# A change to a kernel

A Trainium2 kernel in raw Bass. Each change is traced through the code before it is run; then its result is given, and at the end why.

## The inputs

From the reference program:

~~~python
kernel_name = 'mk_vit_tower_d1_tok_img768_r4_e442e7'
~~~

The reference program's inputs, by name, type and shape:

~~~text
x: float32 [64, 3, 224, 224]
L0_tok_W: float32 [192, 768]
L0_tok_b: float32 [192]
L0_attn_qkv_w: float32 [576, 192]
L0_attn_qkv_b: float32 [576]
L0_attn_ln_g: float32 [192]
L0_attn_ln_b: float32 [192]
L0_ffn_W1: float32 [8, 768, 192]
L0_ffn_b1: float32 [8, 768]
L0_ffn_W2: float32 [8, 192, 768]
L0_ffn_b2: float32 [8, 192]
L0_ffn_Wr1: float32 [192, 192]
L0_ffn_br1: float32 [192]
L0_ffn_Wr2: float32 [8, 192]
L0_ffn_br2: float32 [8]
~~~

## The kernel

This version passes the check below. Parts that the changes do not touch are left out, as marked.

~~~python
from contextlib import ExitStack
import concourse.bass as bass
from concourse import mybir
F32 = mybir.dt.float32
F16 = mybir.dt.float16
BF16 = mybir.dt.bfloat16
U32 = mybir.dt.uint32
I32 = mybir.dt.int32
U16 = mybir.dt.uint16
ALU = mybir.AluOpType
ACT = mybir.ActivationFunctionType
AX = mybir.AxisListType
P = 128
IMAGES = 64
TOKENS = 196
DIM = 192
HI = DIM - P
PATCH_DIM = 768
PCH = PATCH_DIM // P
HEADS = 12
HEAD_DIM = 16
HG = 4
GROUPS = HEADS // HG
ROWS = 2 * HEAD_DIM
HALF = TOKENS // 2
PAIR = 2
PAIRS = IMAGES // PAIR
COLS = PAIR * TOKENS
TILES = PAIR * 2
STEPS = GROUPS * PAIR
ALL_STEPS = PAIRS * STEPS
BETA = 0.2
EPS = 1e-5
SCALE = HEAD_DIM ** -0.5
PW = TOKENS + 2
BLOCKS = 3
PARTS = 3 * ROWS
STACK = PARTS + 2 * HG
MAX_SCALE = 64.0
W_SCALE = 2.0 ** 10
# ... lines 41 to 47 stand in the diff
HIDDEN = 768
FCH = HIDDEN // P
GT = 256
GTILES = GT // P
ROWS_ALL = IMAGES * TOKENS
FGROUPS = ROWS_ALL // GT
T = 512
TJ = T // P
NT = (2 * ROWS_ALL + EXPERTS * (T - 1)) // T
FULL = (2 * ROWS_ALL - EXPERTS * (T - 1) + T - 1) // T
CAP = ROWS_ALL
XROW = 2 * DIM
TAIL = 8
ROW = XROW + 16
PART = HIDDEN // 2
PCHUNKS = FCH // 2
W1_COLS = 5 * PART
W2_COLS = PCHUNKS * DIM
BIAS_COLS = DIM // 2
PACK = W1_COLS + 2 * W2_COLS + BIAS_COLS
LAG = 2
DEEP = 3
MID = 4
MID_PS = 3
RING = 8
SELECT = EXPERTS
# ... lines 74 to 77 left out
def wait(eng, sem, value):
    if not isinstance(value, int) or value > 0:
        eng.wait_ge(sem, value)
class Step:
    def __init__(self, body, kk, ahead):
        k = kk + ahead
        self.s = body * BODY_STEPS + k
        self.pair = body * BODY_PAIRS + k // STEPS
        self.there = not isinstance(body, int) or 0 <= self.s < ALL_STEPS
        self.q = (k // STEPS) % 2
        self.odd = k % 2
        self.group = k % GROUPS
        self.image = (k // GROUPS) % PAIR
        self.first = k % STEPS == 0
        self.before = body + (k // STEPS) // 2
class Pair:
    def __init__(self, body, kk, ahead):
        k = kk // STEPS + ahead
        self.u = body * BODY_PAIRS + k
        self.there = not isinstance(body, int) or 0 <= self.u < PAIRS
        self.q = k % 2
        self.before = body + k // 2
# ... lines 100 to 111 left out
        self.before = sb("before", [P, P], BF16)
        self.ident16 = sb("ident16", [P, P], F16)
def run_bodies(eng, step):
    for kk in range(-FILL, 0):
        step(0, kk)
    for body in range(2):
        for kk in range(BODY_STEPS):
            step(body, kk)
    with eng.Fori(2, BODIES - 2) as body:
        for kk in range(BODY_STEPS):
            step(body, kk)
    for kk in range(BODY_STEPS):
        step(BODIES - 2, kk)
    for kk in range(BODY_STEPS + DRAIN):
        step(BODIES - 1, kk)
def attention_phase(nc, x_t, w_tok, w_qk_a, w_qk_b, w_v_a, w_v_b, b_tok, b_qk, b_v, ln_cols, row_consts, ident_in,
# ... lines 128 to 130 left out
    with ctx:
# ... lines 132 to 137 left out
        wtok = sb("wtok", [P, PCH, DIM])
        wtok_h = sb("wtok_h", [P, PCH, DIM], F16)
        wtok_l = sb("wtok_l", [P, PCH, DIM], F16)
# ... lines 141 to 162 left out
        minus_half = sb("minus_half", [HALF, TILES])
        one_eps = sb("one_eps", [HALF, TILES])
        eps_sq = sb("eps_sq", [HALF, TILES])
        spacer = sb("spacer", [HALF, 1])
        x_buf = [sb(f"x_buf{i}", [P, PCH, COLS]) for i in range(2)]
        x_hi = sb("x_hi", [P, PCH, COLS], F16)
        x_lo = sb("x_lo", [P, PCH, COLS], F16)
        h_buf = sb("h_buf", [HALF, TILES, DIM])
        stats = sb("stats", [HALF, TILES, 6])
        meanvar = sb("meanvar", [HALF, TILES, 2])
        var_eps = [sb(f"var_eps{i}", [HALF, TILES]) for i in range(2)]
        rstd = sb("rstd", [HALF, TILES])
        centred = sb("centred", [HALF, TILES, DIM])
        xn = sb("xn", [HALF, TILES, 2, P])
# ... lines 177 to 188 left out
        v_buf = [sb(f"v_buf{i}", [HALF, TILES, HEADS, 32]) for i in range(2)]
# ... lines 190 to 194 left out
        att = [sb(f"att{i}", [HALF, TILES, DIM]) for i in range(2)]
        blank = sb("blank", [P, ROW], U16)
        eps_n = sb("eps_n", [HALF, TILES])
        minus_one = sb("minus_one", [HALF, TILES])
        h_in = sb("h_in", [HALF, TILES, DIM])
        stats_n = sb("stats_n", [HALF, TILES, 6])
        meanvar_n = sb("meanvar_n", [HALF, TILES, 2])
        var_n = sb("var_n", [HALF, TILES])
        rstd_n = sb("rstd_n", [HALF, TILES])
        shift_n = sb("shift_n", [HALF, TILES])
        xn_n = sb("xn_n", [HALF, TILES, DIM])
        row = [sb(f"row{i}", [HALF, TILES, XROW], F16) for i in range(2)]
# ... lines 207 to 241 left out
        xt_a_ready = sem("xt_a_ready")
        xt_b_ready = sem("xt_b_ready")
        x_high = sem("x_high")
        x_split = sem("x_split")
# ... lines 246 to 283 left out
        xn_n_ready = sem("xn_n_ready")
# ... lines 285 to 322 left out
        def _(sp):
# ... lines 324 to 353 left out
            def store_y(pr):
                if pr.there:
                    sp.wait_ge(y_ready, pr.u + 1)
                    sp.dma_start(rows(total_rows, pr), att[pr.q][:]).then_inc(y_stored[pr.q], 16)
# ... lines 358 to 403 left out
            def step(body, kk):
                k = kk % STEPS
# ... lines 406 to 416 left out
                        for low in range(2):
                            stack(Pair(0, 0, 0), low, g)
                    store_h(Pair(0, 0, 1))
                elif kk < 0:
                    return
                elif k == 0:
                    load_x(Pair(body, kk, 3))
                    load_h(Pair(body, kk, -1))
                elif k == 1:
                    if kk == 1 and not (isinstance(body, int) and body == 0):
                        store_part(body - 1)
                    elif kk == BODY_STEPS + 1:
                        store_part(body)
                    store_parts(Pair(body, kk, 1), 0)
                elif k == 2:
                    store_parts(Pair(body, kk, 1), 1)
                    for g in range(2):
                        for low in range(2):
                            stack(Pair(body, kk, 1), low, g)
                elif k == 3:
                    for low in range(2):
                        stack(Pair(body, kk, 1), low, 2)
# ... lines 439 to 444 stand in the diff
                if kk == 10 and isinstance(body, int) and body == 1:
                    store_biases()
                if kk in (2, 4):
                    load_part(body, kk // 2 - 1)
            run_bodies(sp, step)
            for i in range(2):
                sp.wait_ge(y_stored[i], 16 * PAIRS // 2)
                sp.wait_ge(row_stored[i], 16 * PAIRS // 2)
            sp.wait_ge(pack_stored, 16 * 3 * BODIES)
            sp.wait_ge(bias_stored, 16 * (2 * EXPERTS + 2))
            sp.wait_ge(blanked, 16 * EXPERTS)
            sp.wait_ge(small_in, 16 * len(SMALL))
            sp.wait_ge(wr1_split, WR1_OPS)
            sp.wait_ge(before_set, 1)
        @block.tensor
        def _(pe):
            pe.wait_ge(wtok_split, 2)
            def project_patches(pr, half, c, chunks=range(PCH)):
                if pr.there:
                    if c == 0 and chunks[0] == 0:
                        if isinstance(pr.u, int) and pr.u == 1 and half == 0:
                            pe.wait_ge(xt_a_ready, 1)
                        else:
                            wait(pe, padded_ready, BLOCKS * (pr.u - 1) + (3, 2)[half])
                    tile = 2 * half + c
                    pe.wait_ge(x_lo_ready[half], 2 * pr.u + c + 1)
                    tokens = slice(tile * HALF, (tile + 1) * HALF)
                    out = p_bank[half][0:HALF, c * DIM:(c + 1) * DIM]
                    for f in chunks:
                        nc.tensor.matmul(out, x_hi[:, f, tokens], wtok_h[:, f, :], start=(f == 0), stop=False)
# ... lines 475 to 481 stand in the diff
                    wait(pe, v_ready, PAIR * (pr.u - 1) + n + 1)
                elif n < 4:
                    pe.wait_ge((xt_a_ready, xt_b_ready)[n - 2], pr.u + 1)
                else:
                    pe.wait_ge(padded_ready, BLOCKS * pr.u + n - 3)
                return p_bank[n % 2], p_ready[n % 2]
            def transpose_xn(pr, n):
                if pr.there:
                    if n == 0:
                        pe.wait_ge(xn_ready, pr.u + 1)
                    bank, ready = claim(pr, n)
                    for c in range(TILES):
                        last = nc.tensor.transpose(bank[:, c * HALF:(c + 1) * HALF], xn[:, c, n, :],
                                                   ident[0:HALF, 0:HALF])
                    last.then_inc(ready, 1)
            def project_qk(pr, i):
                if pr.there:
                    if i == 0:
                        pe.wait_ge(x_split, 4 * (pr.u + 1))
                    bank, ready = claim(pr, 2 + i)
                    if i == 0 and isinstance(pr.u, int) and pr.u == 0:
                        pe.wait_ge(h_ready, 3)
# ... lines 504 to 509 left out
            def project_v(pr, im, tiles):
                if pr.there and tiles[0] == 0:
# ... lines 512 to 517 left out
                if pr.there:
                    for c in tiles:
# ... lines 520 to 526 left out
                        last = nc.tensor.matmul(out, x_b[:, tokens], wv_bl[:], start=False, stop=True)
                    if c == 1:
                        last.then_inc(p_ready[im], 1)
            def transpose_back(st):
                if st.there:
# ... lines 532 to 534 left out
                    for u in range(2):
                        last = nc.tensor.transpose(m_bank[0:HALF, u * P:(u + 1) * P],
                                                   mixed[st.odd][:, u * HALF:(u + 1) * HALF], ident[:])
                    last.then_inc(back_ready, 1)
# ... lines 539 to 541 left out
            def scores(st, heads):
                if st.there:
                    if st.image == 0 and heads[0] == 0:
                        pe.wait_ge(q_stacked[st.group], (st.pair + 1) * STACKED)
                        pe.wait_ge(k_stacked[st.group], (st.pair + 1) * STACKED)
                    for hh in heads:
                        head = HG * st.group + hh
                        wait(pe, max_ready, HG * st.s + hh - 1)
                        for u in range(2):
                            last = nc.tensor.matmul(s_bank[hh % 2][0:HALF, u, 0:TOKENS],
# ... lines 552 to 554 left out
                        last.then_inc(s_ready, 1)
            def scores_less_max(st, heads):
                if st.there:
                    if heads[0] == 0:
                        pe.wait_ge(max_rows_ready, st.s + 1)
                    for hh in heads:
                        head = HG * st.group + hh
                        wait(pe, probs_ready, HG * st.s + hh - 1)
                        for v in range(2):
                            out = t_bank[hh % 2][0:HALF, v, 0:TOKENS]
                            last = nc.tensor.matmul(out, k_stack[st.q][:, head, head_cols(st, v)],
                                                    q_stack[st.q][:, head, head_cols(st)], start=True, stop=True)
                        last.then_inc(t_ready, 1)
            def mix(st):
                if st.there:
                    pe.wait_ge(probs_ready, HG * (st.s + 1))
                    if st.first:
                        pe.wait_ge(v_ready, PAIR * (st.pair + 1))
                    wait(pe, mixed_ready, st.s)
                    for v in range(2):
                        for hh in range(HG):
                            last = nc.tensor.matmul(o_bank[32 * hh:32 * hh + 32, 0:TOKENS],
                                                    v_buf[st.q][:, 2 * st.image + v, HG * st.group + hh, :],
                                                    probs[st.odd][:, hh, v, :], start=(v == 0), stop=(v == 1))
                    last.then_inc(o_ready, 1)
            def transpose_max(st):
                if st.there:
                    pe.wait_ge(max_parts_ready, st.s + 1)
                    wait(pe, att_ready, st.s - 2)
                    for u in range(2):
                        last = nc.tensor.transpose(max_tr[:, u, 0:HALF], max_parts[st.odd][:, u, :],
                                                   ident16[0:HALF, 0:HALF])
# ... lines 587 to 604 stand in the diff
                    transpose_xn(Pair(body, kk, 2), 0)
                    transpose_xn(Pair(body, kk, 2), 1)
                elif k == 5:
                    for i in range(BLOCKS):
                        project_qk(Pair(body, kk, 2), i)
            def fill_pipeline():
                first, second = Pair(0, 0, 0), Pair(0, 0, 1)
                for half in range(2):
                    for c in range(2):
                        project_patches(first, half, c)
                pe.wait_ge(weights_in, 16 * len(LOADS))
                pe.wait_ge(consts_set, CONSTS)
                transpose_xn(first, 0)
                transpose_xn(first, 1)
                for c in range(2):
                    project_patches(second, 0, c)
                for i in range(BLOCKS):
                    project_qk(first, i)
                for c in range(2):
                    project_patches(second, 1, c)
                project_v(first, 0, (0, 1))
                project_v(first, 1, (0, 1))
                transpose_xn(second, 0)
# ... lines 628 to 631 left out
            def step(body, kk):
                if kk == -FILL:
                    fill_pipeline()
                scores(Step(body, kk, LOOK), (0, 1))
                mix(Step(body, kk, -1))
                transpose_back(Step(body, kk, -2))
                scores_less_max(Step(body, kk, 0), (0, 1))
                scores(Step(body, kk, LOOK), (2, 3))
                if kk >= 0:
                    between_heads(body, kk)
                scores_less_max(Step(body, kk, 0), (2, 3))
                transpose_max(Step(body, kk, 1))
# ... lines 644 to 647 left out
        def _(dve):
# ... lines 649 to 732 left out
            def statistics_n(pr):
                if pr.there:
                    dve.wait_ge(y_ready, pr.u + 1)
                    for c in range(TILES):
                        nc.vector.bn_stats(stats_n[:, c, :], att[pr.q][:, c, :]).then_inc(stats_n_ready, 1)
                    dve.wait_ge(stats_n_ready, TILES * (pr.u + 1))
                    wait(dve, shift_n_ready, pr.u)
                    wait(dve, var_n_ready, pr.u)
                    nc.vector.memset(spacer[:], 0.0)
                    for c in range(TILES):
                        nc.vector.bn_aggr(meanvar_n[:, c, :], stats_n[:, c, :]).then_inc(meanvar_n_ready, 1)
            def row_maxima(st, heads):
                if st.there:
                    for hh in heads:
                        dve.wait_ge(s_ready, HG * st.s + hh + 1)
                        nc.vector.reduce_max(row_max[st.odd][:, :, hh:hh + 1], s_bank[hh % 2][0:HALF, :, 0:TOKENS],
                                             AX.X).then_inc(max_ready, 1)
            def split_maxima(st):
                if st.there:
                    dve.wait_ge(max_ready, HG * (st.s + 1))
                    wait(dve, max_tr_ready, st.s - 1)
                    parts = max_parts[st.odd][:, :, PARTS:STACK].rearrange("p u (h r) -> p u h r", h=HG)
                    nc.vector.tensor_scalar(parts[:, :, :, 0], row_max[st.odd][:], 1.0 / MAX_SCALE, None, ALU.mult
                                            ).then_inc(max_hi_ready, 1)
                    dve.wait_ge(max_hi_ready, st.s + 1)
                    nc.vector.scalar_tensor_tensor(parts[:, :, :, 1], row_max[st.odd][:], 1.0 / MAX_SCALE,
                                                   parts[:, :, :, 0], ALU.mult, ALU.subtract
                                                   ).then_inc(max_parts_ready, 1)
            def normalise(st):
                if st.there:
                    dve.wait_ge(back_ready, st.s + 1)
# ... lines 764 to 770 stand in the diff
                    out = att[st.q][:, 2 * st.image:2 * st.image + 2, st.group * width:(st.group + 1) * width]
                    nc.vector.tensor_tensor(out.rearrange("p u (h d) -> p u h d", h=HG),
                                            back_tr[:, :, :, 0:HEAD_DIM],
                                            recip[:].to_broadcast([HALF, 2, HG, HEAD_DIM]), ALU.mult
                                            ).then_inc(att_ready, 1)
            def take_h(pr, half):
                if pr.there:
                    dve.wait_ge(p_ready[half], patch_uses(pr.u, half))
                    if half == 0:
                        wait(dve, h_stored, 16 * pr.u)
                        wait(dve, xn_ready, pr.u)
                    h2 = h_buf[:, 2 * half:2 * half + 2, :]
                    nc.vector.scalar_tensor_tensor(
                        h2, p_bank[half][0:HALF, 0:2 * DIM].rearrange("p (c e) -> p c e", c=2), 1.0 / W_SCALE,
                        btok[:].unsqueeze(1).to_broadcast([HALF, 2, DIM]), ALU.mult, ALU.add).then_inc(h_ready, 1)
            def statistics(pr, half):
                if pr.there:
                    dve.wait_ge(h_ready, 2 * pr.u + half + 1)
                    for c in (2 * half, 2 * half + 1):
                        nc.vector.bn_stats(stats[:, c, :], h_buf[:, c, :]).then_inc(stats_ready, 1)
                    if half == 1:
                        dve.wait_ge(stats_ready, TILES * (pr.u + 1))
                        wait(dve, rstd_ready, pr.u)
                        nc.vector.memset(spacer[:], 0.0)
                        for c in range(TILES):
                            nc.vector.bn_aggr(meanvar[:, c, :], stats[:, c, :]).then_inc(meanvar_ready, 1)
# ... lines 797 to 808 left out
            def take_v(pr, im):
                if pr.there:
                    if im == 0:
                        wait(dve, o_ready, STEPS * (pr.u - 1))
# ... lines 813 to 824 left out
            def take_low_plain(pr):
                if pr.there:
                    wait(dve, t_ready, HG * STEPS * (pr.u - 1))
# ... lines 828 to 832 left out
            def take_low_tilde(pr):
                if pr.there:
                    wait(dve, t_ready, HG * STEPS * (pr.u - 1))
                    dve.wait_ge(tilde_hi_ready, pr.u + 1)
                    for stacked in q_stacked + k_stacked:
                        wait(dve, stacked, STACKED * pr.u)
                    nc.vector.scalar_tensor_tensor(qk_lo[:, 1], tilde[:], tilde_scale[:, 0:1], qk_hi[:, 1], ALU.mult,
                                                   ALU.subtract).then_inc(tilde_lo_ready, 1)
            def fill_pipeline():
                first, second = Pair(0, 0, 0), Pair(0, 0, 1)
                for half in range(2):
                    take_h(first, half)
                    statistics(first, half)
                take_xt_a(first)
                split_low(first)
                for half in range(2):
                    take_h(second, half)
                    statistics(second, half)
                add_tilde(first)
                take_v(first, 0)
                take_v(first, 1)
                take_low_plain(first)
                take_low_tilde(first)
                take_xt_a(second)
                split_low(second)
                set_up_rows()
            def step(body, kk):
                k = kk % STEPS
# ... lines 861 to 879 stand in the diff
                    if k == 0:
                        add_tilde(Pair(body, kk, 1))
# ... lines 882 to 891 stand in the diff
                        low_part(body)
                    if kk == 4 and isinstance(body, int) and body == 1:
                        split_biases()
                    if kk == 10 and isinstance(body, int) and body == 0:
                        prepare_router()
            run_bodies(dve, step)
        @block.scalar
        def _(act):
            def high_patches(pr, tile):
                if pr.there:
                    if tile == 0:
                        act.wait_ge(x_in[pr.q], 16 * (pr.before + 1))
                    if not isinstance(pr.u, int) or pr.u > 0:
                        act.wait_ge(p_ready[tile // 2], patch_uses(pr.u - 1, tile // 2))
                    cols = slice(tile * HALF, (tile + 1) * HALF)
                    nc.scalar.copy(x_hi[:, :, cols], x_buf[pr.q][:, :, cols]).then_inc(x_hi_ready, 1)
            for tile in range(TILES):
                high_patches(Pair(0, 0, 0), tile)
            act.wait_ge(weights_in, 16 * len(LOADS))
            for i in range(2):
                if i == 1:
                    for tile in range(TILES):
                        high_patches(Pair(0, 0, 1), tile)
# ... lines 915 to 941 left out
            def take_xt_b(pr):
                if pr.there:
                    act.wait_ge(p_ready[1], USES[1] * pr.u + 2)
                    wait(act, x_split, 4 * pr.u)
                    nc.scalar.activation(xt_b[:], p_bank[1][:, 0:COLS], ACT.Identity, bias=lnc[:, 3:4],
                                         scale=lnc[:, 2:3]).then_inc(xt_b_ready, 1)
# ... lines 948 to 953 left out
            def take_qk(pr, i):
                if pr.there:
                    b = i % 2
                    if i == 0:
                        wait(act, tilde_ready, pr.u)
                        wait(act, plain_lo_ready, pr.u)
                    act.wait_ge(p_ready[b], qk_uses(pr.u, i))
                    out = padded[:, PAIR * i:PAIR * (i + 1), 1:TOKENS + 1]
                    src = p_bank[b][:, 0:COLS].rearrange("p (i n) -> p i n", i=PAIR)
                    nc.scalar.activation(out, src, ACT.Identity, bias=bqk_scaled[:, i:i + 1],
                                         scale=plain_scale[:, 0:1]).then_inc(padded_ready, 1)
            def take_high_plain(pr):
                if pr.there:
                    wait(act, t_ready, HG * STEPS * (pr.u - 1))
                    act.wait_ge(padded_ready, BLOCKS * (pr.u + 1))
                    for stacked in q_stacked + k_stacked:
                        wait(act, stacked, STACKED * pr.u)
                    nc.scalar.copy(qk_hi[:, 0], padded[:, :, 1:TOKENS + 1]).then_inc(plain_hi_ready, 1)
            def take_high_tilde(pr):
                if pr.there:
                    wait(act, t_ready, HG * STEPS * (pr.u - 1))
                    act.wait_ge(tilde_ready, pr.u + 1)
                    wait(act, tilde_lo_ready, pr.u)
                    for stacked in q_stacked + k_stacked:
# ... lines 978 to 994 stand in the diff
                if which == 0:
                    act.wait_ge(stage_in, 16 * 6 * body + 16 * 6)
                    wait(act, pack_stored, 16 * 3 * body)
                    for i in range(3):
                        nc.scalar.activation(W1_PACK[:, i], stage[i][:], ACT.Identity, scale=W_SCALE
                                             ).then_inc(w_hi_ready, 1)
                else:
                    nc.scalar.copy(pack[:, W1_COLS:W1_COLS + W2_COLS], stage_2[:]).then_inc(w_hi_ready, 1)
            def fill_pipeline():
                for u in range(2):
                    pr = Pair(0, 0, u)
                    take_xt_b(pr)
                    split_high(pr)
                    for i in range(BLOCKS):
                        take_qk(pr, i)
                    if u == 0:
                        take_high_plain(pr)
                        take_high_tilde(pr)
            def step(body, kk):
                k = kk % STEPS
                if kk == -FILL:
# ... lines 1016 to 1029 stand in the diff
                    high_patches(Pair(body, kk, 3), 0)
# ... lines 1031 to 1046 stand in the diff
            def inverse_deviation(pr):
                if pr.there:
                    pool.wait_ge(meanvar_ready, TILES * (pr.u + 1))
                    wait(pool, rstd_ready, pr.u)
                    nc.gpsimd.tensor_tensor(var_eps[0][:], meanvar[:, :, 1], one_eps[:], ALU.mult
                                            ).then_inc(var_ready, 1)
                    pool.wait_ge(var_ready, 2 * pr.u + 1)
                    nc.gpsimd.tensor_tensor(var_eps[1][:], var_eps[0][:], eps_sq[:], ALU.add).then_inc(var_ready, 1)
                    pool.wait_ge(var_ready, 2 * pr.u + 2)
                    wait(pool, xn_ready, pr.u)
                    nc.gpsimd.tensor_tensor(rstd[:], var_eps[1][:], minus_half[:], ALU.pow).then_inc(rstd_ready, 1)
            def layernorm(pr):
                if pr.there:
                    pool.wait_ge(h_ready, 2 * (pr.u + 1))
                    nc.gpsimd.tensor_tensor(centred[:], h_buf[:], meanvar[:, :, 0:1].to_broadcast([HALF, TILES, DIM]),
                                            ALU.subtract).then_inc(centred_ready, 1)
                    wait(pool, xt_b_ready, pr.u)
                    pool.wait_ge(rstd_ready, pr.u + 1)
                    pool.wait_ge(centred_ready, pr.u + 1)
                    for n, f0, c0, nf in ((0, 0, 0, P), (1, P, 0, HI), (1, P, HI, HI)):
                        ins = nc.gpsimd.tensor_tensor(xn[:, :, n, c0:c0 + nf], centred[:, :, f0:f0 + nf],
                                                      rstd[:].unsqueeze(2).to_broadcast([HALF, TILES, nf]), ALU.mult)
                    ins.then_inc(xn_ready, 1)
            def split_patches(pr, tiles):
                if pr.there:
                    for tile in tiles:
                        cols = slice(tile * HALF, (tile + 1) * HALF)
                        pool.wait_ge(x_hi_ready, TILES * pr.u + tile + 1)
                        nc.gpsimd.tensor_tensor(x_lo[:, :, cols], x_buf[pr.q][:, :, cols], x_hi[:, :, cols],
                                                ALU.subtract).then_inc(x_lo_ready[tile // 2], 1)
            def add_beside(pr):
                if pr.there:
                    pool.wait_ge(padded_ready, BLOCKS * (pr.u + 1))
                    wait(pool, tilde_ready, pr.u)
                    nc.gpsimd.tensor_tensor(beside[:], padded[:, :, 0:TOKENS], padded[:, :, 2:PW], ALU.add
                                            ).then_inc(beside_ready, 1)
            def sum_rows(pr):
                if pr.there:
                    pool.wait_ge(att_ready, (pr.u + 1) * STEPS)
                    pool.wait_ge(h_loaded, 16 * (pr.u + 1))
                    nc.gpsimd.tensor_tensor(att[pr.q][:], att[pr.q][:], h_in[:], ALU.add).then_inc(y_ready, 1)
            def inverse_deviation_n(pr):
                if pr.there:
# ... lines 1090 to 1096 stand in the diff
                    pool.wait_ge(product_n_ready, pr.u + 1)
                    nc.gpsimd.tensor_tensor(shift_n[:], shift_n[:], minus_one[:], ALU.mult).then_inc(shift_n_ready, 1)
            def low_rows(pr):
                if pr.there:
                    pool.wait_ge(row_hi_ready, pr.u + 1)
                    wait(pool, row_stored[pr.q], 16 * pr.before)
                    nc.gpsimd.tensor_tensor(row[pr.q][:, :, DIM:XROW], xn_n[:], row[pr.q][:, :, 0:DIM], ALU.subtract
                                            ).then_inc(row_lo_ready, 1)
            def low_part(body):
                pool.wait_ge(w_hi_ready, 4 * body + 4)
                nc.gpsimd.tensor_tensor(pack[:, W1_COLS + W2_COLS:], stage_2[:], pack[:, W1_COLS:W1_COLS + W2_COLS],
                                        ALU.subtract).then_inc(part_ready, 1)
            def step(body, kk):
                k = kk % STEPS
                if kk == -FILL:
                    first, second = Pair(0, 0, 0), Pair(0, 0, 1)
                    split_patches(first, (0, 1, 2, 3))
                    split_patches(second, (0, 1))
                    pool.wait_ge(consts_set, CONSTS)
                    inverse_deviation(first)
                    layernorm(first)
                    split_patches(second, (2, 3))
                    add_beside(first)
                    inverse_deviation(second)
                    layernorm(second)
                    pool.wait_ge(setup_n, 4)
                    nc.gpsimd.affine_select(router.before[:], router.ones[:], [[1, P]], ALU.is_gt, 0.0, base=0,
                                            channel_multiplier=-1).then_inc(before_set, 1)
                if k == 0:
                    add_beside(Pair(body, kk, 1))
                    if Pair(body, kk, 1).there:
                        pool.wait_ge(tilde_ready, Pair(body, kk, 1).u + 1)
                    split_patches(Pair(body, kk, 2), (3,))
                elif k == 1:
# ... lines 1131 to 1146 stand in the diff
def expert_phase(nc, packed, slots, total_rows, split_rows, router, out):
    ctx = ExitStack()
    with ctx:
        def sb(name, shape, dt=F32):
            return ctx.enter_context(nc.sbuf_tensor(name, shape, dt))
        def ps(name, shape, dt=F32):
            return ctx.enter_context(nc.psum_tensor(name, shape, dt))
        def sem(name):
            return ctx.enter_context(nc.semaphore(name))
        three = sb("three", [P, P], BF16)
        ids, first_slot, carry = router.ids, router.first_slot, router.carry
        row = [sb(f"row_r{i}", [P, GTILES, ROW], F16) for i in range(RING)]
        xt = [sb(f"xt2{i}", [P, 3, GT], F16) for i in range(2)]
        rh = [sb(f"rh{i}", [P, 2, GT]) for i in range(2)]
        score = sb("score", [P, GTILES, EXPERTS])
        top = sb("top", [P, GTILES, 8])
        top_at = sb("top_at", [P, GTILES, 8], U32)
        top_id = sb("top_id", [P, GTILES, 2])
        gap = [sb(f"gap{i}", [P, GTILES]) for i in range(2)]
        expd = [sb(f"expd{i}", [P, GTILES]) for i in range(2)]
        total = sb("total", [P, GTILES])
        share = sb("share", [P, GTILES])
        onehot = [sb(f"onehot{i}", [P, GTILES, 2, EXPERTS]) for i in range(2)]
# ... lines 1170 to 1277 left out
        def _(sp):
# ... lines 1279 to 1284 left out
            def load_tile(i):
# ... lines 1286 to 1299 left out
                last = i + SELECT - 1
                if last < FGROUPS:
                    sp.wait_ge(sent[last % RING], SENT * (last // RING + 1))
# ... lines 1303 to 1319 left out
        def _(pe):
            def transpose_rows(g):
                if group_there(g):
                    pe.wait_ge(rows_in[g % RING], 16 * (g // RING + 1))
                    wait(pe, xt_ready, g)
                    for b in range(3):
                        for j in range(GTILES):
                            last = nc.tensor.transpose(x_bank[:, b, j * P:(j + 1) * P],
                                                       row[g % RING][:, j, b * P:(b + 1) * P], router.ident16[:])
                    last.then_inc(xt_ps_ready, 1)
            def router_hidden(g):
                if group_there(g):
                    pe.wait_ge(xt_ready, g + 1)
                    wait(pe, rh_ready, 2 * g)
                    for n in range(2):
                        for b, x in enumerate((0, 1, 2, 0, 1)):
                            last = nc.tensor.matmul(r_bank[:, n, :], router.wr1[:, b, n * P:(n + 1) * P],
                                                    xt[g % 2][:, x, :], start=(b == 0), stop=(b == 4))
                    last.then_inc(r1_ready, 1)
            def router_scores(g):
                if group_there(g):
# ... lines 1341 to 1343 left out
                    for j in range(GTILES):
# ... lines 1345 to 1347 left out
                        last = nc.tensor.matmul(score_ps[:, j, :], rh[g % 2][:, 1, cols], router.wr2[1][:], start=False,
                                                stop=True)
                    last.then_inc(score_ps_ready, 1)
# ... lines 1351 to 1379 left out
            def project(n):
# ... lines 1381 to 1388 left out
                for j in range(TJ):
# ... lines 1390 to 1394 left out
                    last = nc.tensor.matmul(o, ml[n % MID][:, cols], high, start=False, stop=False,
                                            skip_group_check=True)
                if c == FCH - 1:
                    for j in range(TJ):
                        last = nc.tensor.matmul(y_bank[j // 2][:, j % 2, 0:DIM], three[:],
                                                wst[q][:, :, PACK - BIAS_COLS:], start=False, stop=True,
                                                skip_group_check=True)
                last.then_inc(used, 1)
# ... lines 1403 to 1641 left out
        def _(act):
# ... lines 1643 to 1647 left out
            def router_relu(g):
                if group_there(g):
                    act.wait_ge(r1_ready, g + 1)
                    wait(act, score_ps_ready, g - 1)
                    for n in range(2):
                        nc.scalar.activation(rh[g % 2][:, n, :], r_bank[:, n, :], ACT.Relu, bias=router.br1[:, n:n + 1],
                                             scale=1.0 / W_SCALE).then_inc(rh_ready, 1)
# ... lines 1655 to 1736 left out
def build(nc, x_t, w_tok, w_qk_a, w_qk_b, w_v_a, w_v_b, b_tok, b_qk, b_v, ln_cols, row_consts, ident, w1_a, w1_b, w2, b1,
# ... lines 1738 to 1743 left out
    def by_pair(rows):
        return rows.rearrange("(u c p) e -> u c p e", c=TILES, p=HALF)
# ... lines 1746 to 1751 left out
def layout(x, L0_tok_W, L0_tok_b, L0_attn_qkv_w, L0_attn_qkv_b, L0_attn_ln_g, L0_attn_ln_b, L0_ffn_W1, L0_ffn_b1,
# ... lines 1753 to 1755 left out
    x = x.reshape(PAIRS, COLS, PCH, P).transpose(0, 3, 2, 1)
# ... lines 1757 to 1773 left out
    return {
        "x_t": x,
        "w_tok": np.asarray(L0_tok_W).T.reshape(PCH, P, DIM).transpose(1, 0, 2),
# ... lines 1777 to 1806 left out
~~~

## The check

Each version is built for the chip and then run in the instruction-level simulator with its race detector on. The run must end, and the outputs must be finite and agree with the reference within bounds. A version can fail by a data race, a semaphore race, a deadlock, NaN or inf, wrong values, a read of memory that it has not written, or a refusal by the build. The simulator fills memory that was never written with NaN and refuses most reads of bytes that still belong to an earlier tile.

## Change 1, to the kernel above

~~~diff
--- before.py
+++ after.py
@@ -41,7 +41,7 @@
 BODY_PAIRS = 2
 BODY_STEPS = BODY_PAIRS * STEPS
 BODIES = PAIRS // BODY_PAIRS
-DRAIN = 2 * STEPS - 1
+DRAIN = 2 * STEPS
 LOOK = 2
 FILL = 4
 EXPERTS = 8
@@ -439,6 +439,7 @@
                     store_y(Pair(body, kk, -1))
                 elif k == 4:
                     store_h(Pair(body, kk, 2))
+                elif k == 5:
                     store_rows(Pair(body, kk, -2))
                 if kk == 3 and isinstance(body, int) and body == 0:
                     blank_memory()
@@ -475,7 +476,7 @@
                         nc.tensor.matmul(out, x_hi[:, f, tokens], wtok_l[:, f, :], start=False, stop=False)
                         ins = nc.tensor.matmul(out, x_lo[:, f, tokens], wtok_h[:, f, :], start=False,
                                                stop=(f == PCH - 1))
-                    if c == 1:
+                    if c == 1 and chunks[-1] == PCH - 1:
                         ins.then_inc(p_ready[half], 1)
             def claim(pr, n):
                 if n < 2:
@@ -587,18 +588,20 @@
                     last.then_inc(max_tr_ready, 1)
             def between_heads(body, kk):
                 k = kk % STEPS
-                if k in (0, 1):
-                    project_patches(Pair(body, kk, 2), 0, k)
+                if k == 0:
+                    project_patches(Pair(body, kk, 2), 0, 0)
+                elif k == 1:
+                    project_patches(Pair(body, kk, 2), 0, 1, range(PCH // 2, PCH))
                 elif k == 2:
-                    project_patches(Pair(body, kk, 2), 1, 0, range(PCH // 2, PCH))
+                    project_patches(Pair(body, kk, 2), 1, 1)
                 elif k == 3:
                     project_v(Pair(body, kk, 1), 0, (0, 1))
             def after_heads(body, kk):
                 k = kk % STEPS
-                if k == 1:
-                    project_patches(Pair(body, kk, 2), 1, 0, range(PCH // 2))
-                elif k == 2:
-                    project_patches(Pair(body, kk, 2), 1, 1)
+                if k == 0:
+                    project_patches(Pair(body, kk, 2), 0, 1, range(PCH // 2))
+                elif k == 1:
+                    project_patches(Pair(body, kk, 2), 1, 0)
                 elif k == 3:
                     project_v(Pair(body, kk, 1), 1, (0, 1))
                 elif k == 4:
@@ -764,7 +767,7 @@
                     wait(dve, att_ready, st.s)
                     if st.first:
                         wait(dve, y_stored[st.q], 16 * st.before)
-                        wait(dve, xn_n_ready, st.pair - 1)
+                        wait(dve, xn_n_ready, TILES * (st.pair - 1))
                     nc.vector.reciprocal(recip[:], back_tr[:, :, :, HEAD_DIM:HEAD_DIM + 1]).then_inc(recip_ready, 1)
                     dve.wait_ge(recip_ready, st.s + 1)
                     width = HG * HEAD_DIM
@@ -861,19 +864,18 @@
                 if kk == -FILL:
                     fill_pipeline()
                 row_maxima(Step(body, kk, LOOK), (0, 1))
-                normalise(Step(body, kk, -2))
                 if kk >= 0:
                     if k == 1:
                         take_low_plain(Pair(body, kk, 1))
                     elif k == 2:
                         take_h(Pair(body, kk, 2), 0)
-                    elif k == 3:
-                        take_h(Pair(body, kk, 2), 1)
+                        statistics(Pair(body, kk, 2), 0)
                     elif k == 4:
                         take_v(Pair(body, kk, 1), 0)
                         take_v(Pair(body, kk, 1), 1)
                     elif k == 5:
                         split_low(Pair(body, kk, 2))
+                normalise(Step(body, kk, -2))
                 row_maxima(Step(body, kk, LOOK), (2, 3))
                 split_maxima(Step(body, kk, LOOK))
                 if kk >= 0:
@@ -882,10 +884,10 @@
                     elif k == 1:
                         take_low_tilde(Pair(body, kk, 1))
                     elif k == 2:
+                        take_h(Pair(body, kk, 2), 1)
+                        statistics(Pair(body, kk, 2), 1)
+                    elif k == 3:
                         statistics_n(Pair(body, kk, -1))
-                    elif k == 3:
-                        statistics(Pair(body, kk, 2), 0)
-                        statistics(Pair(body, kk, 2), 1)
                     elif k == 4:
                         take_xt_a(Pair(body, kk, 2))
                     if kk == 11:
@@ -978,17 +980,16 @@
                         wait(act, stacked, STACKED * pr.u)
                     nc.scalar.activation(qk_hi[:, 1], tilde[:], ACT.Identity, scale=tilde_scale[:, 0:1]
                                          ).then_inc(tilde_hi_ready, 1)
-            def layernorm_n(pr):
+            def layernorm_n(pr, tiles):
                 if pr.there:
                     act.wait_ge(shift_n_ready, pr.u + 1)
                     wait(act, row_lo_ready, pr.u)
-                    for c in range(TILES):
-                        last = nc.scalar.activation(xn_n[:, c, :], att[pr.q][:, c, :], ACT.Identity,
-                                                    bias=shift_n[:, c:c + 1], scale=rstd_n[:, c:c + 1])
-                    last.then_inc(xn_n_ready, 1)
+                    for c in tiles:
+                        nc.scalar.activation(xn_n[:, c, :], att[pr.q][:, c, :], ACT.Identity,
+                                             bias=shift_n[:, c:c + 1], scale=rstd_n[:, c:c + 1]).then_inc(xn_n_ready, 1)
             def high_rows(pr):
                 if pr.there:
-                    act.wait_ge(xn_n_ready, pr.u + 1)
+                    act.wait_ge(xn_n_ready, TILES * (pr.u + 1))
                     wait(act, row_stored[pr.q], 16 * pr.before)
                     nc.scalar.copy(row[pr.q][:, :, 0:DIM], xn_n[:]).then_inc(row_hi_ready, 1)
             def high_part(body, which):
@@ -1016,14 +1017,12 @@
                     fill_pipeline()
                 copy_mixed(Step(body, kk, -1))
                 exponentials(Step(body, kk, 0), (0, 1))
-                if k >= 4:
-                    high_patches(Pair(body, kk, 3), k - 3)
+                if k >= 3:
+                    high_patches(Pair(body, kk, 3), k - 2)
                 elif k == 0:
-                    high_patches(Pair(body, kk, 2), 3)
+                    layernorm_n(Pair(body, kk, -2), (0, 1))
                 elif k == 1:
                     take_high_tilde(Pair(body, kk, 1))
-                elif k == 2:
-                    high_rows(Pair(body, kk, -2))
                 exponentials(Step(body, kk, 0), (2, 3))
                 copy_max_rows(Step(body, kk, 1))
                 if k == 2:
@@ -1031,16 +1030,18 @@
                 if kk >= 0:
                     if k == 0:
                         take_high_plain(Pair(body, kk, 1))
+                    elif k == 1:
+                        layernorm_n(Pair(body, kk, -2), (2, 3))
                     elif k == 3:
-                        layernorm_n(Pair(body, kk, -1))
+                        high_rows(Pair(body, kk, -2))
                     elif k == 4:
                         take_xt_b(Pair(body, kk, 2))
                         split_high(Pair(body, kk, 2))
                     elif k == 5:
                         for i in range(BLOCKS):
                             take_qk(Pair(body, kk, 2), i)
-                    if kk in (8, 10):
-                        high_part(body, kk // 2 - 4)
+                    if kk in (8, 9):
+                        high_part(body, kk - 8)
             run_bodies(act, step)
         @block.gpsimd
         def _(pool):
@@ -1090,7 +1091,7 @@
                     pool.wait_ge(meanvar_n_ready, TILES * (pr.u + 1))
                     nc.gpsimd.tensor_tensor(var_n[:], meanvar_n[:, :, 1], eps_n[:], ALU.add).then_inc(var_n_ready, 1)
                     pool.wait_ge(var_n_ready, pr.u + 1)
-                    wait(pool, xn_n_ready, pr.u)
+                    wait(pool, xn_n_ready, TILES * pr.u)
                     nc.gpsimd.tensor_tensor(rstd_n[:], var_n[:], minus_half[:], ALU.pow).then_inc(rstd_n_ready, 1)
                     pool.wait_ge(rstd_n_ready, pr.u + 1)
                     nc.gpsimd.tensor_tensor(shift_n[:], meanvar_n[:, :, 0], rstd_n[:], ALU.mult).then_inc(product_n_ready, 1)
@@ -1131,16 +1132,16 @@
                     if Pair(body, kk, 1).there:
                         pool.wait_ge(plain_lo_ready, Pair(body, kk, 1).u + 1)
                     sum_rows(Pair(body, kk, -1))
-                elif k == 2:
-                    inverse_deviation_n(Pair(body, kk, -1))
-                    low_rows(Pair(body, kk, -2))
                 elif k == 3:
                     split_patches(Pair(body, kk, 3), (0,))
                     if kk >= 0:
                         inverse_deviation(Pair(body, kk, 2))
                         layernorm(Pair(body, kk, 2))
-                else:
+                elif k > 3:
                     split_patches(Pair(body, kk, 3), (k - 3,))
+                    if kk >= 0 and k == 4:
+                        inverse_deviation_n(Pair(body, kk, -1))
+                        low_rows(Pair(body, kk, -2))
                 if kk == 11:
                     low_part(body)
             run_bodies(pool, step)
~~~

### Trace

1. Hunks in order.
- `DRAIN` goes from `2 * STEPS - 1` (11) to 12.
- SP: `store_rows` moves from k=4 to a new k=5 branch.
- PE: `p_ready[half]` now needs `chunks[-1] == PCH - 1`. The split chunk run becomes half 0, c=1, over k=0 (after heads) and k=1 (between); (1,0) moves to k=1 after heads and (1,1) to k=2 between. Touches `p_bank`, `x_lo_ready`.
- DVE: `normalise` waits `TILES * (st.pair - 1)` on `xn_n_ready`, and now follows the k-dependent `take_*` block. `take_h`/`statistics` gather at k=2; `statistics_n` moves to k=3.
- ACT: `layernorm_n` takes tiles, with one increment per tile. It runs for Pair -2 at k=0 and k=1, and `high_rows` at k=3. `high_patches` tiles 1, 2, 3 of Pair +3 run at k=3, 4, 5. `high_part` runs at kk 8 and 9.
- Pool: its `xn_n_ready` wait is scaled; `inverse_deviation_n` and `low_rows` move to k=4.

2. Can `p_ready` be raised early or twice? PCH = 768/128 = 6. `range(PCH // 2)` ends at 2, so no increment; `range(PCH // 2, PCH)` ends at 5, so one. Calls with the default range end at 5. Each half therefore gives one increment per pair, as `patch_uses` counted before. PE order for pair p+2 is (0,0), (0,1) front, (0,1) back, (1,0), (1,1), all before `project_v` at k=3. Matmuls complete in program order, so the increment covers c=0 too.

3. Is the accumulation in `p_bank[0]` cut by another clear? The Trainium skill on PSUM says a first matmul clears the written bits of the whole bank on its quadrants. Columns c=0 are finished when c=1 opens with `start=(f == 0)`, and only bits are cleared. Between the front and back runs PE issues `transpose_max`, then at the next step `scores`, `mix`, `transpose_back` and `scores_less_max`, all on named tensors other than `p_bank`. The other `p_bank` users stand at k=3, 4, 5, so the half-open group survives.

4. Does bank reuse still wait? `if c == 0 and chunks[0] == 0` fires for (0,0) at k=0 and (1,0) at k=1. For pair 2 these are `padded_ready` 3·1+3 = 6 and 5, i.e. the last takers of each bank (blocks 0 and 2 use bank 0, block 1 bank 1). Each tile also waits `x_lo_ready[half], 2 * pr.u + c + 1`. Tile 3 is split by Pool at k=0 and used at k=2.

5. High patches. At kk=-4, -3, -2, -1, k is 2, 3, 4, 5 and Pair(0, kk, 3) is pair 2, giving tiles 0, 1, 2, 3. In period 0, pair 3 gets tiles 0 to 3 at k=2..5. No tile is skipped or repeated. Overwriting x_hi waits `p_ready[tile // 2]` at `patch_uses(pr.u - 1, ...)`: half 0 closes at k=1 and half 1 at k=2, before tile 2 at k=4. For pair 2 that is pair 1's patches, done in the PE fill. Pool keeps its order, and its wait `x_hi_ready` 4u+tile+1 is only met earlier.

6. Row normalisation, period p, u=p-2.
- ACT tiles 0 and 1 at k=0 wait `shift_n_ready` u+1, produced by Pool at k=4 of period p-1; tiles 2 and 3 follow at k=1. Count after: 4(u+1).
- `high_rows` at k=3 waits `TILES * (pr.u + 1)`. `low_rows` at Pool k=4 waits `row_hi_ready`, and SP stores at k=5.
- xn_n is overwritten by pair u only after `row_lo_ready` u, from Pool k=4 one period earlier; Pool raises that count after its wait on `row_hi_ready`, so it covers ACT's own earlier copy too.

7. Is `att` overwritten while ACT still reads it? Pair p's first `normalise` runs at k=2 of period p into the parity of p-2. It waits `TILES * (st.pair - 1)` = 4(p-1), meaning every tile of pairs 0..p-2. At p=2 this is 4, the four tiles of pair 0; at p=31 it is 120. Pairs 0 and 1 give values ≤ 0, skipped by `wait`. An unscaled value here would have let the write through early; the scaled one closes it.

8. shift_n and rstd_n: `inverse_deviation_n(p-1)` at k=4 waits `xn_n_ready` TILES·(p-1), so pair p-2's ACT reads at k=0 and k=1 have ended before rstd_n, and later shift_n, are rewritten. In `statistics_n` at k=3 the waits `shift_n_ready` and `var_n_ready` at p-1 point to Pool's k=4 of the previous period. Its `y_ready` p comes from Pool k=1.

9. Does the late `normalise` make a cycle? PE `transpose_max` at step kk needs `att_ready` from `normalise` at kk. The work now ahead of it on DVE, besides `statistics` half 0 at k=2, which waits only for the `take_h` before it:
- k=1 `take_low_plain`: its printed wait is `t_ready` 24p, met in the prior period. The remaining lines are left out; its high copy stands on ACT at k=0.
- k=2 `take_h` half 0: PE k=1 between heads.
- k=4 `take_v`: `project_v` at PE k=3, both images.
- k=5 `split_low`: its body is left out; the ACT split is called at k=4, after PE's k=4 transposes.

None needs PE at the same kk. `normalise` at k=2 waits ACT at the end of k=1, and ACT's k=1 needs DVE only up to k=1. No cycle appears.

10. DVE statistics. `take_h` half 0 waits `h_stored` and `xn_ready` at u, covering h_buf and Pool's meanvar reads for the prior pair. Half 1 follows on DVE and waits `p_ready[1]`, raised by PE at k=2 between heads, which does not depend on this DVE tail. `statistics` waits `h_ready` 2u+half+1, which closes the same-engine read after write; before `bn_aggr` it waits `stats_ready` 4(u+1). Is rstd from the previous pair finished? `wait(dve, rstd_ready, pr.u)` answers that.

11. Drain. The last body is 15, with kk 0..23. Pair 31: `sum_rows` at kk=13, `statistics_n` 15, `inverse_deviation_n` 16, `layernorm_n` 18 and 19, `high_rows` 21, `low_rows` 22, `store_rows` 23 (30+3-2 = 31). With DRAIN 11 the store would be missing; 12 includes it. Steps past 191 and pairs past 31 fail `there`. In the register loop body ≤ 13, so pair +3 ≤ 30 exists, and Pair -2 ≥ 2.

12. The weight part. At kk=8, `which` = 0 waits `stage_in` and `pack_stored`; at kk=9 `which` = 1 follows on the same queue, reading the `stage_2` that wait covered. `w_hi_ready` 4·body+4 still stands before Pool's kk=11 reader. SP's `load_part` at kk=4 no longer sits behind `store_rows`; its waits are left out.

13. SP at k=5 blocks on `low_rows` of Pool k=4. That needs ACT k=3 and DVE k=3, neither needing later SP work; `row_stored` for `high_rows` refers to pair p-4, stored two periods before.

14. Weighing. No fault was found. The riskiest access is pair p's `normalise` writing `att` while ACT may still read pair p-2; `wait(dve, xn_n_ready, TILES * (st.pair - 1))` closes it. What remains is a hidden consumer of `xn_n_ready` or a hidden wait tuned to the old order; none is visible. The forecast is a pass.

Verdict before the run: it passes the check (chance of passing: 88 in 100).

### Result

The version passed the check. It also gave the right result on a Trainium2 chip.

## Why change 1 passed

A near version failed with a data race:

~~~text
PsumBankConflict: PSUM bank conflict (core 0): DVE READ(p_bank0) and the earlier PE WRITE(p_bank0) both use PSUM bank 6, partitions 0-31, and nothing orders them: the earlier instruction is PE instruction #452 and engine DVE is only synchronized with PE instructions through #442.
Prior Instruction I-1260 :  PE Matmult out=[dt.float32@p_bank0_set+294:[[512, 128], [1, 98]]] in=[dt.float32@ident_set:[[128, 98], [1, 98]], dt.float32@xn_set+768:[[1024, 98], [1, 128]]] start_tensor_calc=True stop_tensor_calc=True is_transpose=True tile_size=(128, 128) tile_position=(0, 0)  update:S[p_ready0]++1
[cut]
~~~

From that version to this one:

~~~diff
--- before.py
+++ after.py
@@ -477,5 +477,5 @@
                         ins = nc.tensor.matmul(out, x_lo[:, f, tokens], wtok_h[:, f, :], start=False,
                                                stop=(f == PCH - 1))
-                    if c == 1:
+                    if c == 1 and chunks[-1] == PCH - 1:
                         ins.then_inc(p_ready[half], 1)
             def claim(pr, n):
~~~

The easiest place to break is the increment of `p_ready[0]`. The change splits `project_patches(Pair(body, kk, 2), 0, 1, ...)` into `range(PCH // 2)` after the heads at k=0 and `range(PCH // 2, PCH)` between them at k=1. Both calls have c=1. The old split was on half 1 with c=0, where `if c == 1:` raised nothing.

With PCH = 6, the front run ends at chunk 2 and the back run at chunk 5, so `if c == 1 and chunks[-1] == PCH - 1:` gives one increment per half and pair.

The near version lacks the second condition. Each split tile raises `p_ready[0]` twice, and later waits on that count can be met by an earlier increment. Its message names the last `transpose_xn` write of n=0 (`p_bank0_set+294` is 3·98; `xn_set+768` is tile 3, n 0), which carries `update:S[p_ready0]++1`. The DVE reader, likely `take_xt_a`, went ahead synchronised only through #442, before #452.

The deciding rule comes from the code: counted waits assume one increment per use. The message shows the consequence. The Trainium skill's PSUM page says that two engines on one bank and quadrant at once collide on the chip; the near version on a chip: not run.

The trace in hindsight. The forecast was right. Step 2 decided it: it gives the front run's last chunk as 2 and the back run's as 5, hence one increment per half, which is exactly what the near version breaks. Step 14 names another access as the riskiest, the `att` overwrite; its counts, 4 at p=2 and 120 at p=31, recount correctly.

One detail of step 3 is false: it puts `transpose_max` between the front and back runs, but the printed `step` issues it right after `scores_less_max(Step(body, kk, 0), (2, 3))`, ahead of the left-out lines where `after_heads` must be called, so it precedes the front run. It does not touch `p_bank`, so the conclusion of step 3 stands. The drain recounts too: kk 0 to 23 with pair 31 stored at 23.

Some closures lean on left-out lines: step 2 on the body of `patch_uses`, step 9 on `split_low`, step 12 on the waits of `load_part`, step 13 on `store_rows`. The pass in the simulator settles these doubts for the checker, and the correct result on a chip agrees.

To carry over. When a matmul group that signals a counted semaphore is split into several calls and its waits assume one increment per use, run the increment's condition for each part, and check that only the part that ends the group raises the count.
